# A change to a kernel

A Trainium2 kernel in raw Bass. Each change is traced through the code before it is run; then its result is given, and at the end why.

## The inputs

From the reference program:

~~~python
kernel_name = 'mk_adj_resnorm_d2_adj_128_08a8eb'
_drawn_inputs = setup_inputs
def setup_inputs(seed: int = 0):
    np.random.seed(seed)
    _w = jnp.asarray
    def _rec_inputs():
        import jax
        import jax.numpy as jnp
        _gk = jax.random.key(seed)
        x = -0.000929 + 1 * jax.random.normal(jax.random.fold_in(_gk, 1), (2708, 128), jnp.float32)
        _w = (1.0 + jnp.arange(2708, dtype=jnp.float32)) ** -0.5
        _w = _w / _w.mean()
        _pij = jnp.clip(0.00590842 * _w[:, None] * _w[None, :], 0.0, 1.0)
        _a = jax.random.uniform(jax.random.fold_in(_gk, 2), (2708, 2708)) < _pij
        _af = _a.astype(jnp.float32)
        adj = _af
        return x, adj
    x, adj = _rec_inputs()
    def _L0_gnn_setup():
        import jax, jax.numpy as jnp
        import numpy as np
        N, D = (8192, 128)
        EDGE_PROB = 0.005
        COS_EPS = 1e-08
        key = jax.random.key(seed)
        kx, ka = jax.random.split(key)
        x = jax.random.normal(kx, (N, D), dtype=jnp.float32)
        adj = (jax.random.uniform(ka, (N, N)) < EDGE_PROB).astype(jnp.float32)
        return {'t': jnp.float32(0.0), 'x': x, 'adj': adj, 'alpha': jnp.float32(0.5), 'beta': jnp.float32(1.0)}
    _L0_gnn_all = _L0_gnn_setup()
    _L0_gnn_in = {k: v for k, v in _L0_gnn_all.items() if k in ('t', 'alpha', 'beta', )}
    del _L0_gnn_all
    def _L1_gnn_setup():
        import jax, jax.numpy as jnp
        import numpy as np
        N_NODE = 4096
        N_FEA_IN = 128
        N_FEA_OUT = 128
        key = jax.random.key(seed)
        k_x, k_a, k_w, k_att = jax.random.split(key, 4)
        stdv_w = 1.0 / np.sqrt(N_FEA_OUT)
        stdv_a = 1.0 / np.sqrt(2 * N_FEA_OUT)
        X = jax.random.normal(k_x, (N_NODE, N_FEA_IN), dtype=jnp.float32)
        A = jax.random.uniform(k_a, (N_NODE, N_NODE), dtype=jnp.float32)
        W = jax.random.uniform(k_w, (N_FEA_IN, N_FEA_OUT), minval=-stdv_w, maxval=stdv_w, dtype=jnp.float32)
        a = jax.random.uniform(k_att, (1, 2 * N_FEA_OUT), minval=-stdv_a, maxval=stdv_a, dtype=jnp.float32)
        return {'X': X, 'A': A, 'W': W, 'a': a}
    _L1_gnn_all = _L1_gnn_setup()
    _L1_gnn_in = {k: v for k, v in _L1_gnn_all.items() if k in ('W', 'a', )}
    del _L1_gnn_all
    return {
        "x": x,
        "adj": adj,
        "L0_gnn_t": _L0_gnn_in["t"],
        "L0_gnn_alpha": _L0_gnn_in["alpha"],
        "L0_gnn_beta": _L0_gnn_in["beta"],
        "L1_gnn_W": _L1_gnn_in["W"],
        "L1_gnn_a": _L1_gnn_in["a"],
    }
def setup_inputs(seed=0):
    import zlib
    import numpy as np
    out = dict(_drawn_inputs(seed))
    spreads = {}
    factors = {}
    for name, (base, spread) in spreads.items():
        noise = np.random.default_rng([zlib.crc32(name.encode()), seed]).standard_normal(out[name].shape)
        drawn = base * np.exp(spread * noise) if base else spread * noise
        out[name] = jnp.asarray(drawn.astype(out[name].dtype))
    for name, factor in factors.items():
        out[name] = (out[name] * factor).astype(out[name].dtype)
    return out
~~~

## The kernel

This version passes the check below. Parts that the changes do not touch are left out, as marked.

~~~python
from contextlib import ExitStack
import concourse.bass as bass
from concourse import mybir
P = 128
N = 2708
T = 22
NP = T * P
D = 128
LAST = N - (T - 1) * P
CH = [(c * 452, min(452, N - c * 452)) for c in range(6)]
NC = len(CH)
GRP = [(g * 4, min(4, T - g * 4)) for g in range(6)]
SL = [(0, 6), (6, 6), (12, 6), (18, 4)]
UNITS = [(jt, c) for jt in range(T) for c in range(NC)]
NU = len(UNITS)
XS = 1024.0
SLOPE = 0.01
R1N = 11286
DEG = 456
EARLY = 11
# ... lines 21 to 30 stand in the diff
COS_EPS = 1e-8
ALU = mybir.AluOpType
ACT = mybir.ActivationFunctionType
AX = mybir.AxisListType
F32 = mybir.dt.float32
# ... lines 36 to 38 left out
I32 = mybir.dt.int32
class Waiting:
    def __init__(self, eng):
        self.eng = eng
        self.met = {}
    def wait_ge(self, sem, value):
        if value > self.met.get(id(sem), 0):
            self.met[id(sem)] = value
            self.eng.wait_ge(sem, value)
    def covered(self):
        return dict(self.met)
    def only(self, met):
        self.met = dict(met)
class Chain:
    def __init__(self, sem):
        self.sem = sem
        self.n = 0
    def step(self, ins):
        self.n += 1
        ins.then_inc(self.sem, 1)
        return self.n
def rows_of(t):
    return P if t < T - 1 else LAST
def adj_resnorm2_kernel(nc, x, adjT, alpha, beta, W, a, rowk, out):
    with ExitStack() as ctx:
        def sb(name, shape, dt=F32):
            return ctx.enter_context(nc.sbuf_tensor(name, shape, dt))
        def sem(name):
            return ctx.enter_context(nc.semaphore(name))
        AT = sb("AT", [P, T, N], BF16)
        R1 = sb("R1", [P, R1N])
        X = sb("X", [P, NP])
        AO = sb("AO", [P, NP])
        XN = sb("XN", [P, NP])
        Wt = sb("Wt", [P, D])
        ident = sb("ident", [P, P])
        ac = sb("ac", [P, 2])[:, :]
        sm = sb("sm", [P, 22])
        st = sb("st", [P, 13, T])
        flag = sb("flag", [1, 1], I32)
        ln = sb("ln", [P, 2, 12])
        ring = sb("ring", [P, 6, RW])
        hb = ring[:, 0:HB, 0:D]
        U = sb("U", [P, P], BF16)
        ones = sb("ones", [P, 1], BF16)
        rec = sb("rec", [P, T, 2])
        idx = sb("idx", [P, 4, T], U32)
        mk = sb("mk", [P, T])
# ... lines 87 to 94 stand in the diff
        X3 = X[:, :].rearrange("p (t d) -> p t d", t=T)
        AO3 = AO[:, :].rearrange("p (t d) -> p t d", t=T)
        xh = AO[:, 0:NP // 2].bitcast(BF16).rearrange("p (t d) -> p t d", t=T)
        xl = AO[:, NP // 2:NP].bitcast(BF16).rearrange("p (t d) -> p t d", t=T)
        Mb = R1[:, 0:NP]
        AOT = R1[:, NP:2 * NP]
        ES = R1[:, 2 * NP:3 * NP]
        Fp = [R1[:, 3 * NP + q * RW:3 * NP + (q + 1) * RW].bitcast(BF16) for q in range(6)]
        xnh = XN[:, 0:NP // 2].bitcast(FP16)
        xnl = XN[:, NP // 2:NP].bitcast(FP16)
        xp = R1[:, 3 * NP:4 * NP].bitcast(FP16).rearrange("p (t c d) -> p t c d", t=T, c=2)
        xd3 = R1[:, 0:NP].rearrange("p (t d) -> p t d", t=T)
        XWs = XN[:, :].rearrange("p (t d) -> p t d", t=T)
        srows = XN[0:2, :]
        rb = R1[:, 0:NP]
        cb = X[:, :]
        XWn = R1[:, NP:NP + T * (D + 1)].rearrange("p (t d) -> p t d", t=T)
        x1T = [R1[:, q * 512:(q + 1) * 512] for q in range(2)]
# ... lines 113 to 132 stand in the diff
        xpY = R1[:, 2 * NP:3 * NP].bitcast(FP16).rearrange("p (t c d) -> p t c d", t=T, c=2)
        bcol, sig, eal, mone = sm[:, 0:1], sm[:, 1:2], sm[:, 2:3], sm[:, 3:4]
        braw, araw = sm[:, 4:5], sm[:, 5:6]
        half, mhalf = sm[:, 7:8], sm[:, 8:9]
        tiny, ref, is0 = sm[:, 9:10], sm[:, 10:11], sm[:, 11:12]
        onec, colsum = sm[:, 15:16], is0
        pm, top = sm[:, 16:17], sm[0:1, 17:18]
# ... lines 140 to 145 stand in the diff
        xx = AO3
        s_x, s_w = sem("s_x"), sem("s_w")
        s_AT = [sem(f"s_AT{i}") for i in range(T)]
        s_ATd, s_x1d, s_sd, s_rb, s_cb = (sem(n) for n in ("s_ATd", "s_x1d", "s_sd", "s_rb", "s_cb"))
        s_rscat, s_perm, s_cscat, s_cs, s_XWs = (sem(n) for n in ("s_rscat", "s_perm", "s_cscat", "s_cs", "s_XWs"))
        s_Yd, s_x1back = sem("s_Yd"), sem("s_x1back")
        s_Yg = [sem(f"s_Yg{i}") for i in range(4)]
        s_out = [sem(f"s_out{i}") for i in range(HB)]
        s_const, s_norm, s_xlrest = sem("s_const"), sem("s_norm"), sem("s_xlrest")
        s_square, s_colsum, s_xnh, s_xh, s_ealpha = (
            sem(n) for n in ("s_square", "s_colsum", "s_xnh", "s_xh", "s_ealpha"))
        s_sq, s_xn, s_xnl, s_xlfirst, s_pm, s_flag = (
            sem(n) for n in ("s_sq", "s_xn", "s_xnl", "s_xlfirst", "s_pm", "s_flag"))
        s_colmm, s_xnT, s_scale = sem("s_colmm"), sem("s_xnT"), sem("s_scale")
        s_dve, s_dve2, s_top, s_up, s_bcol = (sem(n) for n in ("s_dve", "s_dve2", "s_top", "s_up", "s_bcol"))
        s_logit, s_z, s_exp, s_low, s_esum, s_gather, s_deg, s_degmax, s_aotA, s_aotD = (
            sem(n) for n in ("s_logit", "s_z", "s_exp", "s_low", "s_esum", "s_gather", "s_deg", "s_degmax",
                             "s_aotA", "s_aotD"))
        s_maxl, s_maxz, s_maxT, s_maxo, s_zraw = (sem(n) for n in ("s_maxl", "s_maxz", "s_maxT", "s_maxo", "s_zraw"))
        s_pad, s_xp, s_rs, s_rsum, s_aoT, s_ao = (sem(n) for n in ("s_pad", "s_xp", "s_rs", "s_rsum", "s_aoT", "s_ao"))
        s_spread, s_tail, s_rstd, s_x1 = sem("s_spread"), sem("s_tail"), sem("s_rstd"), sem("s_x1")
        s_x1T, s_x1Tc, s_xwT, s_xwTc, s_xw, s_xwc, s_sc, s_scc = (
            sem(n) for n in ("s_x1T", "s_x1Tc", "s_xwT", "s_xwTc", "s_xw", "s_xwc", "s_sc", "s_scc"))
        s_gset, s_recset, s_rkset, s_tie, s_less, s_diag, s_rowsum, s_rkmm, s_settle, s_idx3 = (
            sem(n) for n in ("s_gset", "s_recset", "s_rkset", "s_tie", "s_less", "s_diag", "s_rowsum", "s_rkmm",
                             "s_settle", "s_idx3"))
        s_scolset, s_refmm, s_refs, s_wexp, s_w3, s_blocks = (
            sem(n) for n in ("s_scolset", "s_refmm", "s_refs", "s_wexp", "s_w3", "s_blocks"))
        s_cdiag, s_cball, s_cbc, s_mask, s_win, s_winmm, s_zt, s_eexp, s_zm, s_ehi, s_E, s_tabh, s_tab = (
# ... lines 175 to 182 stand in the diff
        ATd = nc.dram_tensor("ATd", (NP, N), BF16, kind="Internal").ap()
        x1d = nc.dram_tensor("x1d", (NP, D), F32, kind="Internal").ap()
        sd = nc.dram_tensor("sd", (2, NP), F32, kind="Internal").ap()
        XWd = nc.dram_tensor("XWd", (NP, D + 1), F32, kind="Internal").ap()
        RKd = nc.dram_tensor("RKd", (NP, 2), F32, kind="Internal").ap()
        Yd = nc.dram_tensor("Yd", (NP, D), F32, kind="Internal").ap()
        Yv = Yd.rearrange("(t p) d -> p t d", p=P)
        V, S, G, TE = nc.vector, nc.scalar, nc.gpsimd, nc.tensor
        CONST, ID_OK, PC_OK = 13, 2, 4
        SMALL = [(Wt[:, :], W), (ac, a), (kc[:, :], rowk),
                 (braw, beta.broadcast_to([P, 1])), (araw, alpha.broadcast_to([P, 1]))]
# ... lines 194 to 196 left out
        for g, (t0, nb) in enumerate(GRP):
# ... lines 198 to 202 left out
        SETTLE = [5, 5, 5, 7, 5, 5, 7]
        def less_count(n):
            return n + 1 - (n >= T - 1) - (n >= 2 * T - 1)
        def settled(kind, g):
            return sum(SETTLE[:kind * 4 + g + 1])
# ... lines 208 to 215 left out
        SUMMED = len(blocks_at)
        def z_of(u):
            return tZ[u % NZ][:, 0:CH[UNITS[u][1]][1]]
        def l_of(u):
            return tL[u % NL][:, 0:CH[UNITS[u][1]][1]]
        NV = NU // 2
# ... lines 222 to 263 left out
        def _(eng):
            gp = Waiting(eng)
# ... lines 266 to 269 left out
            G.affine_select(out=ident[:, :], in_=ident[:, :], compare_op=ALU.not_equal, fill=1.0,
                            base=0, pattern=[[-1, P]], channel_multiplier=1).then_inc(s_const, 1)
# ... lines 272 to 280 left out
            G.affine_select(out=U[:, :], in_=U[:, :], compare_op=ALU.is_gt, fill=0.0,
                            base=0, pattern=[[-1, P]], channel_multiplier=1).then_inc(s_const, 1)
# ... lines 283 to 294 left out
            def attention(shifted):
# ... lines 296 to 299 left out
                for u, (jt, c) in enumerate(UNITS):
                    rows, (c0, w) = rows_of(jt), CH[c]
                    z, ES_ = ring[0:rows, u % 6, 0:w], ES[0:rows, c0:c0 + w]
                    if c == 0 and jt == T - 1:
                        gp.wait_ge(s_degmax, 1)
                        G.tensor_tensor(dis, dis, mhalf.broadcast_to([P, T]), ALU.pow)
                    gp.wait_ge(s_exp, 2 * u + 1)
# ... lines 307 to 313 left out
            gp.wait_ge(s_flag, 1)
            beta_large = eng.value_load(flag[0:1, 0:1], min_val=0, max_val=1)
            met = gp.covered()
# ... lines 317 to 322 left out
            gp.wait_ge(s_aotA, 3)
            gp.wait_ge(s_aotD, 3)
            gp.wait_ge(s_esum, NU)
            G.memset(AOT[:, N:NP], 0.0).then_inc(s_pad, 1)
            G.memset(hb[:, 0:2, :], 0.0).then_inc(s_pad, 1)
            for it in range(T):
                m, s = rows_of(it), it % 2
                gp.wait_ge(s_tail, TAIL * it + 7)
                G.tensor_tensor(ln[0:m, s, 9:10], ln[0:m, s, 8:9], mhalf[0:m, :], ALU.pow).then_inc(s_rstd, 1)
            gp.wait_ge(s_x1, T + 1)
            G.memset(onesf, 1.0).then_inc(s_gset, 1)
            G.memset(rs4, 0.0).then_inc(s_gset, 1)
            G.memset(selr, 0.0).then_inc(s_gset, 1)
            gp.wait_ge(s_gset, 3)
            G.memset(selr[0:1, :], 1.0).then_inc(s_gset, 1)
            gp.wait_ge(s_gset, 4)
# ... lines 339 to 345 stand in the diff
                for t in range(t0, t0 + nt):
                    G.indirect_dma_start(out=RKd, out_offset=bass.IndirectOffsetOnAxis(ap=idx[:, 1, t:t + 1], axis=0),
                                         in_=rec[:, t, :], in_offset=None).then_inc(s_rscat, 16)
            gp.wait_ge(s_rscat, 16 * T)
            G.dma_start(rec[:, :, :], RKd.rearrange("(t p) c -> p t c", p=P)).then_inc(s_perm, 16)
            gp.wait_ge(s_perm, 16)
            gp.wait_ge(s_spread, T)
            gp.wait_ge(s_ATd, 32)
            G.tensor_copy(idx[:, 3, :], rec[:, :, 0].bitcast(U32)).then_inc(s_idx3, 1)
            gp.wait_ge(s_idx3, 1)
# ... lines 356 to 362 left out
            gp.wait_ge(s_scolset, 1)
            for g, (t0, nt, _) in enumerate(PARTS[1]):
                gp.wait_ge(s_settle, settled(1, g))
                for t in range(t0, t0 + nt):
                    G.indirect_dma_start(out=XWd, out_offset=bass.IndirectOffsetOnAxis(ap=idx[:, 2, t:t + 1], axis=0),
                                         in_=XWn[:, t, :], in_offset=None).then_inc(s_cscat, 16)
                    if g < 2 and t % 2 and fetched < T:
                        fetch(fetched)
                        fetched += 1
                for _ in range(2 if g < 2 else 0):
                    if fetched < T:
                        fetch(fetched)
                        fetched += 1
# ... lines 376 to 387 stand in the diff
                for t in range(t0, t0 + nt):
                    G.indirect_dma_start(out=Ys[:, t, :], out_offset=None, in_=Yd,
                                         in_offset=bass.IndirectOffsetOnAxis(ap=idx[:, 3, t:t + 1], axis=0)
                                         ).then_inc(s_Yg[g], 16)
            for it in range(T):
                m, s = rows_of(it), it % 2
                gp.wait_ge(s_tail1, 5 * it + 5)
                G.tensor_tensor(ln[0:m, s, 9:10], ln[0:m, s, 8:9], mhalf[0:m, :], ALU.pow).then_inc(s_rstd1, 1)
        @block.scalar
        def _(eng):
            eng.add_instruction(mybir.InstLoadActFuncSet(act_func_set_id=LN_EXP_SET, engine=mybir.EngineType.Activation,
# ... lines 399 to 401 left out
            for t0, nt in ((0, 11), (11, 11)):
                S.activation(xx[:, t0:t0 + nt, :], X3[:, t0:t0 + nt, :], ACT.Square).then_inc(s_square, 1)
            av.wait_ge(s_colmm, 1)
            S.activation(colsum, PSALL[:, 4, 0:1], ACT.Copy).then_inc(s_colsum, 1)
            for g, (t0, nb) in enumerate(GRP):
                av.wait_ge(s_xnT, g + 1)
                S.activation(xnh[:, t0 * P:(t0 + nb) * P], PSALL[:, g % 2, 0:nb * P], ACT.Copy).then_inc(s_xnh, 1)
            S.activation(xh, X3, ACT.Copy).then_inc(s_xh, 1)
            av.wait_ge(s_w, W_IN)
            S.activation(eal, araw, ACT.Exp, scale=-1.0).then_inc(s_ealpha, 1)
            def attention(shifted):
                for u, (jt, c) in enumerate(UNITS):
# ... lines 414 to 416 left out
                    if shifted:
                        S.activation(z, z, ACT.Exp).then_inc(s_exp, 1)
                    else:
                        av.wait_ge(s_bcol, 1)
                        S.activation(z, z, ACT.Exp, scale=bcol[0:rows, :]).then_inc(s_exp, 1)
# ... lines 422 to 431 left out
                for c in range(0, NC, 2):
                    c0, w = CH[c]
# ... lines 434 to 440 left out
            met = av.covered()
# ... lines 442 to 447 left out
            def xw_part(part, g):
                t0, nb = GRP[g]
                w = nb * P
                if part == "rows":
# ... lines 452 to 454 left out
                    S.activation(x1T[g % 2][:, 0:w], PSALL[:, 4, 0:w], ACT.Copy).then_inc(s_x1Tc, 1)
                elif part == "products":
                    av.wait_ge(s_xwT, g + 1)
                    S.activation(XWT[g % 2][:, 0:w], PSALL[:, 5, 0:w], ACT.Copy).then_inc(s_xwTc, 1)
# ... lines 459 to 461 left out
                else:
                    av.wait_ge(s_sc, g + 1)
                    S.activation(srows[:, t0 * P:t0 * P + w], PSALL[0:2, 7, 0:w], ACT.Copy).then_inc(s_scc, 1)
# ... lines 465 to 468 left out
            S.dma_start(srow.unsqueeze(2), sd[1:2, :].rearrange("o (t p u) -> (o p) t u", p=P, u=1),
                        allow_slow_non_contiguous=True).then_inc(s_rb, 16)
# ... lines 471 to 473 left out
            for kind in range(2):
                for lt in range(T):
                    end = min((lt + 1) * P, N)
                    rows = end - lt * P
                    if end < N:
                        av.wait_ge(s_less, less_count(n))
                        av.wait_ge(s_rkset, 1 + 5 * kind)
                        av.wait_ge(s_rowsum, rowsums)
                        S.activation(Cb[3][0:rows, end:N], Cb[n % 3][0:rows, end:N], ACT.Copy,
                                     accum_out=racc["rc"[kind]][0:rows, 0, lt:lt + 1]).then_inc(s_rowsum, 1)
                        rowsums += 1
                    n += 1
                    if kind == 1 and lt == REFS:
                        av.wait_ge(s_refs, 7)
                        S.activation(wu, wu, ACT.Exp).then_inc(s_wexp, 1)
# ... lines 489 to 546 stand in the diff
            for g in range(1, len(GRP), 2):
                t0, nb = GRP[g]
                av.wait_ge(s_YTT, g + 1)
                av.wait_ge(s_YTd, 3)
                S.activation(Y3[:, t0:t0 + nb, :], PSALL[:, g % 2, 0:nb * P].rearrange("p (b d) -> p b d", b=nb),
                             ACT.Copy).then_inc(s_Y3a, 1)
        @block.vector
        def _(eng):
            dv = Waiting(eng)
            own = Chain(s_dve)
            def scale_of(n, source, factor, up, down):
                dv.wait_ge(s_scale, 2 * n + 1)
                k = own.step(V.tensor_reduce(top, source[0], AX.X, ALU.max))
                dv.wait_ge(own.sem, k)
# ... lines 561 to 563 left out
                dv.wait_ge(own.sem, k)
                V.reciprocal(up, down).then_inc(s_up, 1)
            for h, (t0, nt) in enumerate(((0, 11), (11, 11))):
                dv.wait_ge(s_square, h + 1)
                V.tensor_reduce(sq[:, t0:t0 + nt], xx[:, t0:t0 + nt, :], AX.X, ALU.add).then_inc(s_sq, 1)
# ... lines 569 to 573 left out
            def split_low(g):
# ... lines 575 to 577 left out
                V.tensor_tensor(xnl[:, sl], PSALL[:, g % 2, 0:nb * P], xnh[:, sl], ALU.subtract).then_inc(s_xnl, 1)
# ... lines 579 to 627 left out
            def attention(shifted):
# ... lines 629 to 669 left out
                for c in range(1, NC, 2):
                    c0, w = CH[c]
# ... lines 672 to 678 left out
            met = dv.covered()
# ... lines 680 to 685 left out
            own = Chain(s_dve2)
# ... lines 687 to 788 left out
            def settle(kind, g):
# ... lines 790 to 793 left out
                at = settled(kind, g) - SETTLE[4 * kind + g]
# ... lines 795 to 814 left out
            def references():
                dv.wait_ge(s_perm, 16)
                dv.wait_ge(s_gset, 4)
                V.tensor_copy(rsrt, rec[:, :, 1]).then_inc(s_refs, 1)
                copies = rs4[:, 0:126].rearrange("p (k c) -> p k c", k=3)
                V.tensor_copy(copies[:, :, 0:21], rec[:, 1:T, 1].unsqueeze(1).broadcast_to([P, 3, T - 1])).then_inc(s_refs, 1)
                V.tensor_copy(copies[:, :, 21:42],
                              rec[:, 0:T - 1, 1].unsqueeze(1).broadcast_to([P, 3, T - 1])).then_inc(s_refs, 1)
# ... lines 823 to 825 left out
                V.tensor_tensor(wl, rsrt, PSALL[:, 1, 0:T], ALU.subtract).then_inc(s_refs, 1)
# ... lines 827 to 829 left out
                dv.wait_ge(s_gset, 5)
                n = 0
                for q in range(3):
                    for src, start in ((wu[:, 1:T], P + 42 * q), (wl[:, 0:T - 1], 21 + 42 * q)):
# ... lines 834 to 836 left out
                        V.tensor_tensor(W3[1][:, cols], src, W3[0][:, cols], ALU.subtract).then_inc(s_w3, 1)
# ... lines 838 to 845 left out
            V.tensor_copy(XWn[:, :, D], scol).then_inc(s_scolset, 1)
            rank_start(1)
            for lt in range(T):
                rank_step(1, lt)
                if lt == REFS:
# ... lines 851 to 857 stand in the diff
            V.tensor_tensor(zt3, ident[:, :].unsqueeze(1).broadcast_to([P, T, P]),
                            cs.unsqueeze(2).broadcast_to([P, T, P]), ALU.mult).then_inc(s_cdiag, 1)
            for g, (t0, nb) in enumerate(GRP):
                dv.wait_ge(s_cball, g + 1)
                V.tensor_copy(cb[:, t0 * P:(t0 + nb) * P], PSALL[:, 6 + g % 2, 0:nb * P]).then_inc(s_cbc, 1)
            dv.wait_ge(s_cbc, 6)
            dv.wait_ge(s_refs, 7)
            V.tensor_scalar(mk[:, :], cb3[:, :, 0], ref, 0.0, ALU.add, ALU.is_gt).then_inc(s_mask, 1)
            V.tensor_scalar(low[:, 0:T - 1], cb3[:, 0:T - 1, P - 1], is0, 0.0, ALU.add, ALU.is_le).then_inc(s_mask, 1)
            V.tensor_scalar(low[:, T - 1:T], cb3[:, T - 1:T, LAST - 1], is0, 0.0, ALU.add, ALU.is_le).then_inc(s_mask, 1)
            dv.wait_ge(s_mask, 3)
            V.tensor_scalar(low, low, is_l, None, ALU.mult).then_inc(s_mask, 1)
            dv.wait_ge(s_mask, 4)
            V.scalar_tensor_tensor(mk[:, :], mk[:, :], is_u, low, ALU.mult, ALU.add).then_inc(s_mask, 1)
# ... lines 872 to 970 stand in the diff
            V.memset(orow, 1.0).then_inc(s_orow, 1)
            dv.wait_ge(s_YTa, 3)
            dv.wait_ge(s_YTd, 3)
            dv.wait_ge(s_ypad, 1)
            dv.wait_ge(s_orow, 1)
            for g in range(0, len(GRP), 2):
                t0, nb = GRP[g]
# ... lines 978 to 982 left out
            dv.wait_ge(s_dve2, k)
            V.scalar_tensor_tensor(pm, up_y, -1.0, down_y, ALU.mult, ALU.max).then_inc(s_pm, 1)
            scale_of(1, (PSALL[0:1, 2, 0:P], PSALL[:, 2, 0:1]), 1.0, up_y, down_y)
            dv.wait_ge(s_up, 2)
            for g, (t0, nt) in enumerate(SL):
                dv.wait_ge(s_Yg[g], 16 * nt)
                at = 12 + 2 * g
                split2(Ys[:, t0:t0 + nt, :], xpY[:, t0:t0 + nt], up_y, at + 1)
            def out_rows(it):
# ... lines 992 to 994 left out
                V.tensor_scalar(h, h, ln[0:m, s, 6:7], ln[0:m, s, 9:10], ALU.subtract, ALU.mult).then_inc(s_fin, 1)
            for it in range(T):
# ... lines 997 to 1002 left out
                V.tensor_reduce(h, PSALL[0:m, it % 6, 0:2 * D].rearrange("p (c d) -> p d c", c=2), AX.X,
                                ALU.add).then_inc(s_tail1, 1)
# ... lines 1005 to 1012 left out
        def _(eng):
# ... lines 1014 to 1095 left out
            met = pe.covered()
# ... lines 1097 to 1170 left out
            def rank_step(kind, lt):
# ... lines 1172 to 1178 left out
                pe.wait_ge(s_less, less_count(n))
# ... lines 1180 to 1185 left out
                m.then_inc(s_rkmm, 1)
            def references():
                pe.wait_ge(s_refs, 3)
                pe.wait_ge(s_settle, settled(0, 3))
                TE.transpose(PSALL[:, 0, 0:P], rs4, ident[:, :]).then_inc(s_refmm, 1)
                TE.matmul(PSALL[:, 1, 0:T], selr, rsrt, start=True, stop=True).then_inc(s_refmm, 1)
            def block_sums(t):
                pe.wait_ge(s_w3, 12)
                pe.wait_ge(s_wexp, 2)
                pe.wait_ge(s_refs, 6)
                pe.wait_ge(s_settle, settled(1, 0))
                pe.wait_ge(s_AT[t], 32)
                for c, (c0, w) in enumerate(CH):
                    if c == 5:
                        pe.wait_ge(s_settle, settled(1, 0))
                    for q in range(2):
                        m = TE.matmul(PSALL[:, c, 0:w], W3[q][:, t * P:(t + 1) * P], AT[:, t, c0:c0 + w],
                                      start=(t == 0 and q == 0), stop=(t == T - 1 and q == 1))
                    m.then_inc(s_blocks, 1)
            for lt in range(T):
                rank_step(0, lt)
            for lt in range(T):
                rank_step(1, lt)
                if lt == REFS:
# ... lines 1210 to 1221 stand in the diff
                          start=True, stop=True).then_inc(s_cball, 1)
            for t in range(MID, MID + 3):
                block_sums(t)
            pe.wait_ge(s_mask, 5)
            pe.wait_ge(s_cbc, 6)
            TE.matmul(PSALL[0:1, 6, 0:T], n_below, mk[:, :], start=True, stop=True).then_inc(s_winmm, 1)
            TE.matmul(PSALL[0:1, 7, 0:T], n_above, mk[:, :], start=True, stop=True).then_inc(s_winmm, 1)
            for t in range(MID + 3, T):
# ... lines 1230 to 1252 stand in the diff
                                          start=False, stop=False)
                for b, c0, w in pair:
                    TE.matmul(PSALL[:, b, 0:1], U[0:1, :], ones[0:1, :], start=False, stop=True).then_inc(s_num, 1)
            for v in range(NV + LAG):
                if v < NV:
                    num(v)
# ... lines 1259 to 1265 stand in the diff
            pe.wait_ge(s_YTa, 3)
            pe.wait_ge(s_YTd, 3)
            pe.wait_ge(s_ypad, 1)
            for g, (t0, nb) in enumerate(GRP):
                if g >= 2 and g % 2 == 0:
# ... lines 1271 to 1273 left out
                for q in range(nb):
                    m = TE.transpose(PSALL[:, g % 2, q * P:(q + 1) * P], YT[:, (t0 + q) * P:(t0 + q + 1) * P],
# ... lines 1276 to 1293 left out
def kernel(x, adj, L0_gnn_t, L0_gnn_alpha, L0_gnn_beta, L1_gnn_W, L1_gnn_a):
# ... lines 1295 to 1301 left out
    at = np.zeros((NP, N), adj.dtype)
# ... lines 1303 to 1319 left out
~~~

## The check

Each version is built for the chip and then run in the instruction-level simulator with its race detector on. The run must end, and the outputs must be finite and agree with the reference within bounds. A version can fail by a data race, a semaphore race, a deadlock, NaN or inf, wrong values, a read of memory that it has not written, or a refusal by the build. The simulator fills memory that was never written with NaN and refuses most reads of bytes that still belong to an earlier tile. The race detector takes semaphore waits and drains, with what follows from them, as order. Queue order serves between TensorE's matmuls and transposes, except in the row-tile case below; on another engine it does not order a compute instruction's write after an earlier compute instruction's read, whatever the distance. It also counts as data races, when nothing orders them, two engines on one PSUM bank and 32-partition quadrant, reads included; two matmuls from different row tiles of one tiling mode into one bank and quadrant; and two Pool instructions in which different Q7 cores both read or both write the same 16 partitions, the cores being counted from each operand's start partition. A wait on an engine's compute instruction covers its earlier compute instructions. Most reads of SBUF or PSUM bytes last written under another tensor's name are refused, padding included.

## Change 1, to the kernel above

~~~diff
--- before.py
+++ after.py
@@ -21,10 +21,11 @@
 HB = 5
 RW = 452
 LN_EXP_SET = 6
-WN = 4
+WN = 3
+DENB = 3 * ((T + WN - 1) // WN)
+EMPTY = -2.0 ** 30
 MID, REFS = 13, 5
 TINY = 2.0 ** -64
-LNZ = -40.0
 WMAX = 80.0
 BETA_PLAIN = 16.0
 LN_EPS = 1e-5
@@ -87,8 +88,8 @@
         mk2 = ring[:, 5, 256:256 + T]
         kc = sb("kc", [P, 6])
         is_u, is_l, tab_part, e_part, n_above, n_below = (kc[:, q:q + 1] for q in range(6))
-        win = sb("win", [1, 4 * T], I32)
-        winf = ring[0:1, 5, 0:4 * T]
+        win = sb("win", [1, 5 * T], I32)
+        winf = ring[0:1, 5, 0:6 * T]
         racc = {w: ring[:, 4, o:o + 2 * T].rearrange("p (q t) -> p q t", q=2) for w, o in (("r", 0), ("c", 64))}
         tie = ring[:, 3, 0:P].bitcast(BF16).rearrange("p (q j) -> p q j", q=2)
         PSALL = ctx.enter_context(nc.psum_tensor("PSALL", [P, 8, 512], F32))
@@ -113,20 +114,27 @@
         XWT = [R1[:, 1024 + q * 512:1024 + (q + 1) * 512] for q in range(2)]
         Cb = [R1[:, 5654 + q * 1408:5654 + (q + 1) * 1408].bitcast(BF16) for q in range(4)]
         W3 = [XN[:, q * 1408:(q + 1) * 1408].bitcast(BF16) for q in range(2)]
-        zt = R1[:, 2 * NP:3 * NP]
-        zt3 = zt.rearrange("p (t j) -> p t j", t=T)
+        DEN0 = N
+        NDEN = T + 2 * WN
+        den_f = R1[:, DEN0:DEN0 + T * P]
+        den_f3 = den_f.rearrange("p (t j) -> p t j", t=T)
+        den_b = R1[:, DEN0:DEN0 + NDEN * P].bitcast(BF16).rearrange("p (t c j) -> p t c j", t=NDEN, c=2)
+        zt = den_f
+        zt3 = den_f3
+        RB1 = DEN0 + NDEN * P
+        rb01 = R1[:, RB1:RB1 + N]
+        emptied = R1[:, RB1:RB1 + T * D // 2].bitcast(BF16)
+        tab = R1[:, RB1 + N:RB1 + N + N // 2].bitcast(BF16)
+        fw = R1[:, RB1 + N + N // 2:RB1 + N + N // 2 + WN * P]
+        fw3 = fw.rearrange("p (t j) -> p t j", t=WN)
+        rest = RB1 + N + N // 2 + WN * P
+        EX = AO[:, 1408:2816].bitcast(BF16)
+        Ehi = ring[:, :, :].rearrange("p s w -> p (s w)")[:, 0:1408].bitcast(BF16)
         cb3 = cb.rearrange("p (t j) -> p t j", t=T)
-        den_f = [R1[:, NP:2 * NP], R1[:, 2 * NP:3 * NP]]
-        den_b = [v.bitcast(BF16).rearrange("p (t c j) -> p t c j", t=T, c=2) for v in den_f]
-        fw = R1[:, 3 * NP:3 * NP + WN * P]
-        fw3 = fw.rearrange("p (t j) -> p t j", t=WN)
-        tab = R1[:, 3 * NP + WN * P:3 * NP + WN * P + N // 2].bitcast(BF16)
-        Ehi, EX = (AO[:, q * 1408:(q + 1) * 1408].bitcast(BF16) for q in range(2))
-        rest = 3 * NP + WN * P + N // 2
-        spare = [AO[:, q * RW:(q + 1) * RW] for q in range(3)]
-        slots = [ring[:, q, :] for q in range(6)] + [R1[:, rest + q * RW:rest + (q + 1) * RW] for q in range(2)] + spare
-        NZ, NL = 7, 4
-        tL, tZ = slots[3:3 + NL], slots[0:3] + slots[3 + NL:]
+        slots = [ring[:, 5, :], R1[:, rest:rest + RW]] + [AO[:, q * RW:(q + 1) * RW] for q in range(3)]
+        slots += [ring[:, q, :] for q in range(5)]
+        NZ, NL = 7, 3
+        tL, tZ = slots[0:NL], slots[NL:]
         YT = R1[:, 0:NP]
         Y3 = R1[:, NP:2 * NP].rearrange("p (t d) -> p t d", t=T)
         Ys = XWs
@@ -140,6 +148,8 @@
         up_x, down_x, up_y, down_y = (sm[:, q:q + 1] for q in range(18, 22))
         sq, nrm, rn, deg, dis, rs, rrs, scol, srow, cs, rsrt, wu, wl = (st[:, i, :] for i in range(13))
         onesf, rs4, selr = (ring[:, q, 0:P] for q in range(3))
+        onesb = ring[:, 3, 2 * P:2 * P + P // 2].bitcast(BF16)
+        c99, c01, isempty = rs, rrs, dis
         orow = ring[0:1, 5, 0:P]
         base = sq
         low = mk2[:, 0:T]
@@ -175,8 +185,9 @@
             sem(n) for n in ("s_cdiag", "s_cball", "s_cbc", "s_mask", "s_win", "s_winmm", "s_zt", "s_eexp", "s_zm",
                              "s_ehi", "s_E", "s_tabh", "s_tab"))
         s_denz, s_dene, s_denb = sem("s_denz"), sem("s_dene"), sem("s_denb")
-        s_num, s_ln, s_zi, s_leaky, s_sub, s_att1, s_guard, s_y = (
-            sem(n) for n in ("s_num", "s_ln", "s_zi", "s_leaky", "s_sub", "s_att1", "s_guard", "s_y"))
+        s_num, s_ln, s_z1, s_sub, s_att1, s_y = (sem(n) for n in ("s_num", "s_ln", "s_z1", "s_sub", "s_att1", "s_y"))
+        s_empty, s_emptymm, s_rbm, s_rb01, s_c99, s_winset = (
+            sem(n) for n in ("s_empty", "s_emptymm", "s_rbm", "s_rb01", "s_c99", "s_winset"))
         s_ypad, s_YTa, s_YTd, s_orow, s_YTT, s_Y3d, s_Y3a, s_yp = (
             sem(n) for n in ("s_ypad", "s_YTa", "s_YTd", "s_orow", "s_YTT", "s_Y3d", "s_Y3a", "s_yp"))
         s_H, s_tail1, s_rstd1, s_fin = sem("s_H"), sem("s_tail1"), sem("s_rstd1"), sem("s_fin")
@@ -339,7 +350,8 @@
             gp.wait_ge(s_sd, 16)
             gp.wait_ge(s_scc, 6)
             G.memset(XN[:, :], 0.0).then_inc(s_gset, 1)
-            gp.wait_ge(s_gset, 5)
+            G.memset(onesb, 1.0).then_inc(s_gset, 1)
+            gp.wait_ge(s_gset, 6)
             gp.wait_ge(s_recset, 2)
             for g, (t0, nt, _) in enumerate(PARTS[0]):
                 gp.wait_ge(s_settle, settled(0, g))
@@ -376,12 +388,8 @@
             gp.wait_ge(s_cs, 16)
             for t in range(fetched, T):
                 fetch(t)
-            for u in range(NU):
-                gp.wait_ge(s_ln, u + 1)
-                gp.wait_ge(s_leaky, u + 1)
-                G.tensor_tensor(z_of(u), z_of(u), l_of(u), ALU.subtract).then_inc(s_sub, 1)
             gp.wait_ge(s_y, NU)
-            gp.wait_ge(s_guard, NU)
+            gp.wait_ge(s_sub, NU)
             G.memset(YT[:, N:NP], 0.0).then_inc(s_ypad, 1)
             gp.wait_ge(s_Yd, 32)
             for g, (t0, nt) in enumerate(SL):
@@ -489,58 +497,46 @@
                         S.activation(wl, wl, ACT.Exp, scale=SLOPE).then_inc(s_wexp, 1)
             av.wait_ge(s_zt, 2)
             S.activation(zt, zt, ACT.Exp).then_inc(s_eexp, 1)
-            def den_exp(jt):
-                s = jt % 2
-                av.wait_ge(s_win, 6)
-                wide = eng.value_load(win[0:1, 3 * T + jt:3 * T + jt + 1], min_val=0, max_val=1)
-                av.wait_ge(s_denz, 2 * (jt + 1))
+            reg = {}
+            def den_exp(jt, wide):
+                if not wide:
+                    av.wait_ge(s_win, 7)
+                    reg["wide"] = eng.value_load(win[0:1, 3 * T + jt:3 * T + jt + 1], min_val=0, max_val=1)
                 met = av.covered()
-                with eng.If(wide == 0):
-                    S.activation(fw, fw, ACT.Exp).then_inc(s_dene, 1)
+                with eng.If(reg["wide"] == wide):
+                    av.wait_ge(s_denz, 2 * (jt + 1))
+                    part = den_f if wide else fw
+                    S.activation(part, part, ACT.Exp).then_inc(s_dene, 1)
                 av.only(met)
-                with eng.Else():
-                    S.activation(den_f[s], den_f[s], ACT.Exp).then_inc(s_dene, 1)
-                av.only(met)
-            def scores(u):
-                jt, c = UNITS[u]
-                c0, w = CH[c]
-                av.wait_ge(s_rb, 32)
-                av.wait_ge(s_cs, 16)
-                if u < NZ:
-                    av.wait_ge(s_blocks, 6 * T)
-                    av.wait_ge(s_E, 1)
-                else:
-                    av.wait_ge(s_y, u - NZ + 1)
-                S.activation(z_of(u), rb[:, c0:c0 + w], ACT.Identity, bias=cs[:, jt:jt + 1]).then_inc(s_zi, 1)
-            den_exp(0)
             av.wait_ge(s_zm, 1)
-            av.wait_ge(s_x1d, 16)
             S.activation(Ehi, zt, ACT.Copy).then_inc(s_ehi, 1)
+            den_exp(0, 0)
+            den_exp(0, 1)
             for c, (c0, w) in enumerate(CH):
                 av.wait_ge(s_blocks, 6 * (T - 1) + c + 1)
+                av.wait_ge(s_rb01, 1)
                 S.activation(tab[:, c0:c0 + w], PSALL[:, c, 0:w], ACT.Copy).then_inc(s_tabh, 1)
-            for u in range(2):
-                scores(u)
             for v in range(NV):
                 jt, cp = v // 3, v % 3
                 for u in (2 * v, 2 * v + 1):
                     av.wait_ge(s_num, u + 1)
                     if u < NL:
                         av.wait_ge(s_E, 1)
+                        av.wait_ge(s_winset, 2)
                     else:
-                        av.wait_ge(s_guard, u - NL + 1)
+                        av.wait_ge(s_sub, u - NL + 1)
                     av.wait_ge(s_const, CONST)
                     S.activation(l_of(u), PSALL[:, 6 + u % 2, 0:CH[UNITS[u][1]][1]], ACT.Ln, bias=tiny).then_inc(s_ln, 1)
-                if cp == 1 and jt + 1 < T:
-                    den_exp(jt + 1)
-                if v + 1 < NV:
-                    for u in (2 * v + 2, 2 * v + 3):
-                        scores(u)
+                if cp == 0 and jt + 1 < T:
+                    den_exp(jt + 1, 0)
                 for u in (2 * v, 2 * v + 1):
                     av.wait_ge(s_sub, u + 1)
-                    S.activation(z_of(u), z_of(u), ACT.Exp).then_inc(s_att1, 1)
+                    av.wait_ge(s_c99, 2)
+                    S.activation(z_of(u), z_of(u), ACT.Exp, bias=c01[:, jt:jt + 1]).then_inc(s_att1, 1)
+                if cp == 2 and jt + 1 < T:
+                    den_exp(jt + 1, 1)
             av.wait_ge(s_y, NU)
-            av.wait_ge(s_guard, NU)
+            av.wait_ge(s_sub, NU)
             for c in range(1, NC, 2):
                 c0, w = CH[c]
                 S.activation(YT[:, c0:c0 + w], PSALL[:, c, 0:w], ACT.Copy).then_inc(s_YTa, 1)
@@ -851,7 +847,23 @@
                     references()
                 for g in settles_after(1, lt):
                     settle(1, g)
+            empty_ok = own.step(V.tensor_scalar(isempty, deg, 0.0, EMPTY, ALU.is_equal, ALU.mult))
+            dv.wait_ge(s_rkmm, less_count(2 * T - 1))
+            dv.wait_ge(s_rowsum, less_count(2 * T - 1))
+            dv.wait_ge(s_diag, 2 * T)
+            dv.wait_ge(s_dve2, empty_ok)
+            V.tensor_tensor(emptied.rearrange("p (t j) -> p t j", t=T), ident[:, :].unsqueeze(1).broadcast_to([P, T, P]),
+                            isempty.unsqueeze(2).broadcast_to([P, T, P]), ALU.mult).then_inc(s_empty, 1)
+            for c, (c0, w) in enumerate(CH):
+                dv.wait_ge(s_emptymm, c + 1)
+                V.tensor_tensor(rb[:, c0:c0 + w], rb[:, c0:c0 + w], PSALL[:, 6 + c % 2, 0:w], ALU.add).then_inc(s_rbm, 1)
+            dv.wait_ge(s_rbm, 6)
+            V.tensor_scalar(rb01, rb[:, 0:N], SLOPE, None, ALU.mult).then_inc(s_rb01, 1)
+            for q in range(2):
+                V.memset(winf[0:1, 5 * T + q:6 * T:2], float(T + q * WN)).then_inc(s_winset, 1)
             dv.wait_ge(s_cs, 16)
+            V.tensor_scalar(c99, cs, 1.0 - SLOPE, None, ALU.mult).then_inc(s_c99, 1)
+            V.tensor_scalar(c01, cs, SLOPE, None, ALU.mult).then_inc(s_c99, 1)
             dv.wait_ge(s_rkmm, less_count(2 * T - 1))
             dv.wait_ge(s_rowsum, less_count(2 * T - 1))
             dv.wait_ge(s_diag, 2 * T)
@@ -872,99 +884,111 @@
             V.tensor_scalar(zt, cb, ref, None, ALU.add).then_inc(s_zt, 1)
             dv.wait_ge(s_zt, 1)
             V.scalar_tensor_tensor(zt, zt, SLOPE, zt, ALU.mult, ALU.max).then_inc(s_zt, 1)
-            lof, hif, bf, ff = (winf[0:1, q * T:(q + 1) * T] for q in range(4))
+            lof, hif, bf, ff, of, sf = (winf[0:1, q * T:(q + 1) * T] for q in range(6))
             dv.wait_ge(s_winmm, 2)
+            dv.wait_ge(s_winset, 2)
             V.tensor_copy(lof, PSALL[0:1, 6, 0:T]).then_inc(s_win, 1)
             V.tensor_scalar(hif, PSALL[0:1, 7, 0:T], -1.0, float(T), ALU.mult, ALU.add).then_inc(s_win, 1)
             dv.wait_ge(s_win, 2)
             V.tensor_scalar(bf, lof, float(T - WN), None, ALU.min).then_inc(s_win, 1)
             V.tensor_tensor(ff, hif, lof, ALU.subtract).then_inc(s_win, 1)
             dv.wait_ge(s_win, 4)
+            V.tensor_tensor(of, sf, bf, ALU.subtract).then_inc(s_win, 1)
             V.tensor_scalar(ff, ff, WN + 0.5, None, ALU.is_gt).then_inc(s_win, 1)
-            dv.wait_ge(s_win, 5)
-            V.tensor_copy(win[0:1, :], winf[0:1, :]).then_inc(s_win, 1)
+            dv.wait_ge(s_win, 6)
+            V.tensor_copy(win[0:1, :], winf[0:1, 0:5 * T]).then_inc(s_win, 1)
             where = {}
             def den_scores(jt):
-                s = jt % 2
-                d3 = den_f[s].rearrange("p (t j) -> p t j", t=T)
-                cbj = cb3[:, jt, :].unsqueeze(1)
-                dv.wait_ge(s_win, 6)
+                dv.wait_ge(s_win, 7)
                 where["base"] = eng.value_load(win[0:1, 2 * T + jt:2 * T + jt + 1], min_val=0, max_val=T - WN)
                 where["wide"] = eng.value_load(win[0:1, 3 * T + jt:3 * T + jt + 1], min_val=0, max_val=1)
-                dv.wait_ge(s_cscat, 16 * T)
-                if jt >= 1:
-                    dv.wait_ge(s_denb, 18 * jt)
-                    dv.wait_ge(s_E, 1)
-                if jt >= 2:
-                    dv.wait_ge(s_num, 6 * (jt - 1))
                 met = dv.covered()
                 with eng.If(where["wide"] == 0):
-                    V.tensor_tensor(fw3, cbj.broadcast_to([P, WN, P]),
+                    if jt:
+                        dv.wait_ge(s_denb, DENB * jt)
+                    V.tensor_tensor(fw3, cb3[:, jt, :].unsqueeze(1).broadcast_to([P, WN, P]),
                                     rsrt[:, bass.ds(where["base"], WN)].unsqueeze(2).broadcast_to([P, WN, P]),
                                     ALU.add).then_inc(s_denz, 1)
                     dv.wait_ge(s_denz, 2 * jt + 1)
                     V.scalar_tensor_tensor(fw, fw, SLOPE, fw, ALU.mult, ALU.max).then_inc(s_denz, 1)
                 dv.only(met)
-                with eng.Else():
-                    V.tensor_tensor(d3, cbj.broadcast_to([P, T, P]), rsrt.unsqueeze(2).broadcast_to([P, T, P]),
-                                    ALU.add).then_inc(s_denz, 1)
-                    dv.wait_ge(s_denz, 2 * jt + 1)
-                    V.scalar_tensor_tensor(den_f[s], den_f[s], SLOPE, den_f[s], ALU.mult, ALU.max).then_inc(s_denz, 1)
-                dv.only(met)
             def den_halves(jt):
-                s = jt % 2
-                d3 = den_f[s].rearrange("p (t j) -> p t j", t=T)
-                hi_, lo_ = den_b[s][:, :, 0, :], den_b[s][:, :, 1, :]
-                at = 18 * jt
-                dv.wait_ge(s_dene, jt + 1)
+                s = T + jt % 2 * WN
                 met = dv.covered()
                 with eng.If(where["wide"] == 0):
-                    V.tensor_copy(hi_[:, bass.ds(where["base"], WN), :], fw3).then_inc(s_denb, 1)
-                    dv.wait_ge(s_denb, at + 1)
-                    V.tensor_tensor(lo_[:, bass.ds(where["base"], WN), :], fw3, hi_[:, bass.ds(where["base"], WN), :],
-                                    ALU.subtract).then_inc(s_denb, 17)
+                    dv.wait_ge(s_dene, jt + 1)
+                    if jt >= 2:
+                        dv.wait_ge(s_num, 6 * (jt - 1))
+                    V.tensor_copy(den_b[:, s:s + WN, 0, :], fw3).then_inc(s_denb, 1)
+                    dv.wait_ge(s_denb, DENB * jt + 1)
+                    V.tensor_tensor(den_b[:, s:s + WN, 1, :], fw3, den_b[:, s:s + WN, 0, :],
+                                    ALU.subtract).then_inc(s_denb, DENB - 1)
                 dv.only(met)
-                with eng.Else():
-                    for g, (t0, nb) in enumerate(GRP):
-                        f, k = fw3[:, 0:nb, :], at + 3 * g
-                        if g:
-                            dv.wait_ge(s_denb, k)
-                        V.tensor_copy(f, d3[:, t0:t0 + nb, :]).then_inc(s_denb, 1)
-                        dv.wait_ge(s_denb, k + 1)
-                        V.tensor_copy(hi_[:, t0:t0 + nb, :], f).then_inc(s_denb, 1)
-                        dv.wait_ge(s_denb, k + 2)
-                        V.tensor_tensor(lo_[:, t0:t0 + nb, :], f, hi_[:, t0:t0 + nb, :], ALU.subtract).then_inc(s_denb, 1)
+            def den_all(jt):
+                met = dv.covered()
+                with eng.If(where["wide"] == 1):
+                    if jt:
+                        dv.wait_ge(s_denb, DENB * jt)
+                        dv.wait_ge(s_num, 6 * jt)
+                    dv.wait_ge(s_E, 1)
+                    V.tensor_tensor(den_f3, cb3[:, jt, :].unsqueeze(1).broadcast_to([P, T, P]),
+                                    rsrt.unsqueeze(2).broadcast_to([P, T, P]), ALU.add).then_inc(s_denz, 1)
+                    dv.wait_ge(s_denz, 2 * jt + 1)
+                    V.scalar_tensor_tensor(den_f, den_f, SLOPE, den_f, ALU.mult, ALU.max).then_inc(s_denz, 1)
+                    dv.wait_ge(s_dene, jt + 1)
+                    for g, t in enumerate(range(0, T, WN)):
+                        nb, at = min(WN, T - t), DENB * jt + 3 * g
+                        if at:
+                            dv.wait_ge(s_denb, at)
+                        V.tensor_copy(fw3[:, 0:nb, :], den_f3[:, t:t + nb, :]).then_inc(s_denb, 1)
+                        dv.wait_ge(s_denb, at + 1)
+                        V.tensor_copy(den_b[:, t:t + nb, 0, :], fw3[:, 0:nb, :]).then_inc(s_denb, 1)
+                        dv.wait_ge(s_denb, at + 2)
+                        V.tensor_tensor(den_b[:, t:t + nb, 1, :], fw3[:, 0:nb, :], den_b[:, t:t + nb, 0, :],
+                                        ALU.subtract).then_inc(s_denb, 1)
                 dv.only(met)
             den_scores(0)
             den_halves(0)
             dv.wait_ge(s_eexp, 1)
-            dv.wait_ge(s_x1d, 16)
             V.tensor_tensor(zt3, zt3, mk[:, :].unsqueeze(2).broadcast_to([P, T, P]), ALU.mult).then_inc(s_zm, 1)
             dv.wait_ge(s_ehi, 1)
+            dv.wait_ge(s_x1d, 16)
             V.scalar_tensor_tensor(EX, Ehi, e_part, zt, ALU.mult, ALU.add).then_inc(s_E, 1)
+            den_all(0)
             for c, (c0, w) in enumerate(CH):
                 dv.wait_ge(s_tabh, c + 1)
                 V.scalar_tensor_tensor(tab[:, c0:c0 + w], tab[:, c0:c0 + w], tab_part, PSALL[:, c, 0:w],
                                        ALU.mult, ALU.add).then_inc(s_tab, 1)
-            def leaky(u):
-                dv.wait_ge(s_zi, u + 1)
-                V.scalar_tensor_tensor(z_of(u), z_of(u), SLOPE, z_of(u), ALU.mult, ALU.max).then_inc(s_leaky, 1)
+            def attention_scores(u):
+                jt, c = UNITS[u]
+                c0, w = CH[c]
+                dv.wait_ge(s_c99, 2)
+                dv.wait_ge(s_rb01, 1)
+                if u < NZ:
+                    dv.wait_ge(s_E, 1)
+                    dv.wait_ge(s_blocks, 6 * T)
+                else:
+                    dv.wait_ge(s_y, u - NZ + 1)
+                V.scalar_tensor_tensor(z_of(u), rb[:, c0:c0 + w], c99[:, jt:jt + 1], rb01[:, c0:c0 + w],
+                                       ALU.add, ALU.max).then_inc(s_z1, 1)
             for u in range(2):
-                leaky(u)
+                attention_scores(u)
             for v in range(NV):
                 jt, cp = v // 3, v % 3
                 if cp == 0 and jt + 1 < T:
                     den_scores(jt + 1)
-                if v + 1 < NV:
-                    for u in (2 * v + 2, 2 * v + 3):
-                        leaky(u)
                 for u in (2 * v, 2 * v + 1):
-                    dv.wait_ge(s_att1, u + 1)
-                    V.scalar_tensor_tensor(z_of(u), l_of(u), LNZ, z_of(u), ALU.is_gt, ALU.mult).then_inc(s_guard, 1)
+                    if u + 2 < NU:
+                        attention_scores(u + 2)
+                    dv.wait_ge(s_ln, u + 1)
+                    dv.wait_ge(s_z1, u + 1)
+                    V.tensor_tensor(z_of(u), z_of(u), l_of(u), ALU.subtract).then_inc(s_sub, 1)
                 if cp == 1 and jt + 1 < T:
                     den_halves(jt + 1)
+                if cp == 2 and jt + 1 < T:
+                    den_all(jt + 1)
             dv.wait_ge(s_y, NU)
-            dv.wait_ge(s_guard, NU)
+            dv.wait_ge(s_att1, NU)
             for c in range(0, NC, 2):
                 c0, w = CH[c]
                 V.tensor_copy(YT[:, c0:c0 + w], PSALL[:, c, 0:w]).then_inc(s_YTd, 1)
@@ -1210,12 +1234,22 @@
                     references()
                 if lt in blocks_at:
                     block_sums(blocks_at[lt])
-            for t in range(SUMMED, MID):
+            for t in range(SUMMED, SUMMED + 2):
+                block_sums(t)
+            pe.wait_ge(s_empty, 1)
+            pe.wait_ge(s_gset, 6)
+            pe.wait_ge(s_settle, settled(1, 2))
+            for c, (c0, w) in enumerate(CH):
+                if c >= 2:
+                    pe.wait_ge(s_rbm, c - 1)
+                TE.matmul(PSALL[:, 6 + c % 2, 0:w], onesb, emptied[:, c0:c0 + w], start=True, stop=True).then_inc(s_emptymm, 1)
+            for t in range(SUMMED + 2, MID):
                 block_sums(t)
             pe.wait_ge(s_cdiag, 1)
             pe.wait_ge(s_gset, 4)
             pe.wait_ge(s_settle, settled(1, 2))
             for g, (t0, nb) in enumerate(GRP):
+                pe.wait_ge(s_rbm, 6)
                 if g >= 2:
                     pe.wait_ge(s_cbc, g - 1)
                 TE.matmul(PSALL[:, 6 + g % 2, 0:nb * P], onesf, zt[:, t0 * P:(t0 + nb) * P],
@@ -1230,23 +1264,25 @@
                 block_sums(t)
             reg = {}
             def num(v):
-                jt, s = v // 3, (v // 3) % 2
+                jt = v // 3
                 pair = [(6 + q, *CH[UNITS[2 * v + q][1]]) for q in range(2)]
-                pe.wait_ge(s_win, 6)
+                pe.wait_ge(s_win, 7)
                 if v % 3 == 0:
                     reg["lo"] = eng.value_load(win[0:1, jt:jt + 1], min_val=0, max_val=T)
                     reg["hi"] = eng.value_load(win[0:1, T + jt:T + jt + 1], min_val=0, max_val=T)
-                pe.wait_ge(s_denb, 18 * (jt + 1))
-                if v:
-                    pe.wait_ge(s_ln, 2 * v)
+                    reg["off"] = eng.value_load(win[0:1, 4 * T + jt:4 * T + jt + 1], min_val=0, max_val=T + WN)
+                pe.wait_ge(s_denb, DENB * (jt + 1))
                 pe.wait_ge(s_E, 1)
-                pe.wait_ge(s_tab, UNITS[2 * v + 1][1] + 1)
-                for b, c0, w in pair:
+                for q, (b, c0, w) in enumerate(pair):
+                    pe.wait_ge(s_tab, UNITS[2 * v + q][1] + 1)
+                    if v:
+                        pe.wait_ge(s_ln, 2 * v - 1 + q)
                     TE.matmul(PSALL[:, b, 0:w], EX[:, jt * P:(jt + 1) * P], tab[:, c0:c0 + w], start=True, stop=False)
                 with eng.If(reg["lo"] < reg["hi"]):
                     with eng.Fori(reg["lo"], reg["hi"]) as k:
+                        at = nc.s_assert_within(k + reg["off"], 0, NDEN - 1, skip_runtime_bounds_check_because="a window tile, or one of all")
                         for part in range(2):
-                            d = den_b[s][:, bass.ds(k, 1), part, :].rearrange("p o j -> p (o j)")
+                            d = den_b[:, bass.ds(at, 1), part, :].rearrange("p o j -> p (o j)")
                             for b, c0, w in pair:
                                 TE.matmul(PSALL[:, b, 0:w], d,
                                           AT[:, bass.ds(k, 1), c0:c0 + w].rearrange("p o j -> p (o j)"),
@@ -1259,7 +1295,7 @@
                 if v >= LAG:
                     for u in (2 * (v - LAG), 2 * (v - LAG) + 1):
                         jt, c = UNITS[u]
-                        pe.wait_ge(s_guard, u + 1)
+                        pe.wait_ge(s_att1, u + 1)
                         pe.wait_ge(s_XWs, 16)
                         TE.matmul(PSALL[:, c, 0:CH[c][1]], XWs[:, jt, :], z_of(u),
                                   start=(jt == 0), stop=(jt == T - 1)).then_inc(s_y, 1)
~~~

### Trace

1. The diff in order.
   - Constants: `WN` 4 to 3, new `DENB` and `EMPTY`, `LNZ` gone.
   - `win` grows to 5T columns and `winf` (ring 5) to 6T.
   - R1 is laid out again: `den_f`, `den_b` with 28 tiles, `zt` aliased to `den_f`, then `rb01`/`emptied`, `tab`, `fw` and one slot. `Ehi` moves from AO to the ring. Slots become `NZ, NL = 7, 3`.
   - New aliases `onesb`, `c99`, `c01`, `isempty`, and new semaphores.
   - Pool: one more memset on `s_gset`; its subtract loop leaves.
   - ACT: `den_exp` splits into narrow and wide and moves; `scores` leaves; Exp takes the bias `c01`.
   - DVE: a block for empty rows, the `win` arithmetic, `den_scores`/`den_halves`/`den_all`, `attention_scores`, the subtract.
   - PE: `emptymm` in banks 6 and 7, and `num` with an offset.

2. R1 in columns (11286 available). `DEN0` = 2708 and 28·128 = 3584, so `RB1` = 6292. `rb01` ends at 9000, `tab` at 10354, `fw` at 10738, the slot at 11190. It fits.
   `den_b` has 7168 bf16 values, which is 28·2·128. AO slots end at 1356, under `EX` at 1408. `Ehi` takes ring words 0 to 1407, which reach 52 words into slot 3; `onesb` is at words 256 to 319 of that slot and is not touched.

3. Does `zt` at 2708..5523 strike `XWn` (2816..5653) before its scatter ends? The write follows `dv.wait_ge(s_cs, 16)`, and `cs` comes out of the scattered `XWd`. Its DMA is in lines left out. The old `zt` at 5632 already met the last 22 words of `XWn` behind this wait. No fault is shown here.

4. Are `emptied` and `rb01` ordered on shared bytes? Both start at 6292. PE reads `emptied` and raises `s_emptymm`; DVE adds chunk c after `dv.wait_ge(s_emptymm, c + 1)`, and writes `rb01` only after `dv.wait_ge(s_rbm, 6)`. Cb bytes there are released by the waits on `s_rkmm`, `s_rowsum` and `s_diag` above. PE reuses a bank after `pe.wait_ge(s_rbm, c - 1)`. Ordered.
   `onesb` is written by Pool, and PE waits for `s_gset` at 6.

5. Does the algebra hold? max(r + 0.99c, 0.01r) + 0.01c equals max(r + c, 0.01(r + c)). An empty row has r near -2^30, so z is near -1e7 and Exp gives 0, in place of the old guard.

6. `winf`: `sf` spans 110..131, and the two memsets with step 2 fill 11 columns each with 22 and 25. `of` = sf − bf. For a narrow tile, `at = k + off` gives 22 + (k − base) or 25 + (k − base), the tiles that `den_halves` writes.
   For a wide tile, `den_all` writes tiles 0..21, while `off` stays at sf − bf, never 0. That would read other tiles. It matters only if some window exceeds 3 tiles, which depends on the data.

7. Counts on `s_denb`: `DENB` = 3·((22 + 2)//3) = 24. Narrow gives 1 + 23. Wide has range(0, 22, 3), 8 groups of 3. Equal on both paths; `s_denz` gets 2 on either, `s_dene` 1.

8. The steady loop, for v = 30 (jt 10, cp 0). DVE runs `den_scores(11)`, then scores u = 62, waiting for `s_y` at 56, then subtracts u = 60. ACT takes Ln for 60 and 61 (slot waits `s_sub` at 58 and 59), then `den_exp(11, 0)`, whose `s_denz` is already given at the head of this trip. `den_halves(11)` follows at cp 1, v = 31. That order is sound: in the loop ACT raises `s_dene` before it needs anything DVE does after `den_halves`. The last trips need no further `den_exp`.

9. The first `den_exp` is outside that loop. DVE, in program order:
   `den_scores(0)`
   `den_halves(0)`
   `dv.wait_ge(s_eexp, 1)`
   the `zt3` multiply with `.then_inc(s_zm, 1)`.
   ACT, in program order:
   `S.activation(zt, zt, ACT.Exp).then_inc(s_eexp, 1)`
   `av.wait_ge(s_zm, 1)`
   `S.activation(Ehi, zt, ACT.Copy).then_inc(s_ehi, 1)`
   `den_exp(0, 0)`.
   Does each side wait for something that stands behind the other's wait?

10. With tile 0 narrow, `win` column 3T is 0. `den_scores(0)` writes `fw` and brings `s_denz` to 2. `den_halves(0)` enters `eng.If(where["wide"] == 0)` and executes `dv.wait_ge(s_dene, jt + 1)`, that is `s_dene` at 1.
    The only increments of `s_dene` are in `den_exp`, and the first call now follows `av.wait_ge(s_zm, 1)`. The only increment of `s_zm` is the DVE multiply after `den_halves(0)`. So DVE waits at `s_dene` = 0 and ACT at `s_zm` = 0.
    The old file called `den_exp(0)` before that ACT wait; the diff removes that call and puts the new one after `Ehi`. No other printed line raises either semaphore, and the Trainium skill's PSUM page calls the ScalarE and VectorE queues strict FIFO, so neither queue passes its blocked wait.

11. Could tile 0 be wide and skip this? Then `den_halves(0)` skips its body and the start goes through, but step 6 applies: tile 0 would read from a wrong offset. Tile 0 holds one end of the sorted column scores. Row and column scores come from the same projection with weights of one scale, so the crossing window at an extreme should touch two or three row tiles, not more than three. Narrow is much the likelier.

12. Remaining places, briefly. z and l slots on ring bytes wait for `s_E`, which follows the reads of `Ehi`; ring 5 as an l slot follows `s_num`, behind `s_win` at 7. `YT` writes on ACT wait for `s_sub` at NU, which follows every DVE read of `rb`. These close.

13. Ranking: the cycle in steps 9 and 10 is met first and on every schedule in which tile 0 is narrow, before any num matmul runs. The wide offset is conditional and later. The forecast is that DVE and ACT stop for ever at `s_dene` and `s_zm`.

Verdict before the run: it deadlocks (chance of passing: 4 in 100).

### Result

The version deadlocked.

~~~text
DeadlockException: Deadlock detected!
simulate(): machine quiescent with 7 timeline(s) still parked — deadlock:
  Core 0: DVE waits for ACT, ACT waits for DVE.
  The program has branches, so an instruction said to be still to come may never run.
  Core 0: DVE is stuck at I-7536 (TensorCopy, kernel.py:922): s_dene (Sem230) is 0 and must be >= 1. ACT I-2701 (Activation, kernel.py:509) would add 1, but comes 5 instructions after I-2687, where ACT is stuck; 43 more instructions would add to it.
  Core 0: ACT is stuck at I-2687 (Activation, kernel.py:512): s_zm (Sem224) is 0 and must be >= 1. DVE I-7542 (TensorTensor, kernel.py:953) would add 1, but comes 4 instructions after I-7536, where DVE is stuck.
  Core 0: PL is stuck at I-1033 (EventSemaphore, just before kernel.py:393): s_y (Sem237) is 0 and must be >= 132. PE I-16161 (Matmult, kernel.py:1300) would add 1, but comes 60 instructions after I-16004, where PE is stuck; 131 more instructions would add to it.
  Core 0: PE is stuck at I-16004 (EventSemaphore, just before kernel.py:1280): s_denb (Sem231) is 0 and must be >= 24. DVE I-7536 (TensorCopy, kernel.py:922) would add 1, but DVE is stuck at it; 571 more instructions would add to it.
  Core 0: SP is stuck at I-95 (EventSemaphore, just before kernel.py:262): s_Y3d (Sem249) is 0 and must be >= 2. DVE I-10339 (TensorCopy, kernel.py:1003) would add 1, but comes 1411 instructions after I-7536, where DVE is stuck; 2 more instructions would add to it.
~~~

## Trying a fix

Steps 9 and 10 found this fault. DVE I-7536 is the TensorCopy in `den_halves(0)`, held with `s_dene` at 0. ACT I-2687 is the `Ehi` copy, held with `s_zm` at 0. Moving the narrow call ahead of `av.wait_ge(s_zm, 1)` breaks the cycle; the wide call must stay behind.

~~~diff
--- before.py
+++ after.py
@@ -509,7 +509,7 @@
                     S.activation(part, part, ACT.Exp).then_inc(s_dene, 1)
                 av.only(met)
+            den_exp(0, 0)
             av.wait_ge(s_zm, 1)
             S.activation(Ehi, zt, ACT.Copy).then_inc(s_ehi, 1)
-            den_exp(0, 0)
             den_exp(0, 1)
             for c, (c0, w) in enumerate(CH):
~~~

`den_exp(0, 0)` needs only `s_win` at 7 and `s_denz` at 2, both raised before `den_halves(0)`, and it touches `fw`, apart from `zt`. DVE then gets `s_dene`, raises `s_zm`, and ACT goes on. `den_exp(0, 1)` still follows `Ehi`, as `den_all(0)` needs `s_E`. No count or space changes. The risk is a fault hidden so far: a window above 3 tiles would meet the offset of step 6, and left-out waits on `s_rb` or `s_cscat` cannot be checked. Chance of passing: 66 in 100.

The patched version passed the check.

The run confirms the cure on both sides of the start-up; the patched version was not run on a chip. It adds no wait. The pass does not show that a wide tile ran. Another place to mend is `of`, which a wide tile needs at 0 and which stays `sf` minus `bf`.

## Why change 1 failed

The deciding rule, from the Trainium skill's PSUM page, is that the ScalarE and VectorE queues are strict FIFO; its page on debugging hangs names unsatisfiable waits as a usual cause. Before the change, `den_exp(0)` stood ahead of `av.wait_ge(s_zm, 1)`, and that order protected these lines. A chip would hang too (not run).

The trace in hindsight. The forecast was right, by the right cause. Step 10, on the order set out in step 9, decided it.

Step 11's narrow tile 0 was a guess from the data; the message settles it, since DVE stops in the narrow branch. Its counts agree: 1 + 43 increments on `s_dene` are 22 tiles times two branches, and 1 + 571 on `s_denb` are 22 · (2 + 24).

Step 6's second fault, the wide offset, is still in the patched version. That version passed, so the check brought no sign of it; the outcome alone does not show whether any tile was wide. Step 3 rested on the left-out DMA of `cs`.

To carry over. When a change moves a call that raises a semaphore past a wait on the same engine, list both engines' waits and increments in program order for the first trip outside the loop, not only for the steady loop.
